# Two-hop relational graph attention over sorted edges, then a layer norm

A Trainium2 kernel in raw Bass, and a series of changes to it. Each change is traced through the code, then its result is given.

A first stage orders edges by key through transpose passes and writes types, marks, links and first indices to DRAM. Each of the two hops then runs `NGRP` groups of `CG` = 32 chunks, software-pipelined so that a step forms the logits of group g and the weighted sums of group g - 1. GpSimd gathers embedding rows into a two-slot `G`, the tensor engine fills `psX`, `psL` and `psY`, the Scalar engine takes exponentials, and the Vector engine reduces logits and accumulates into `acc`. A closing stage per hop handles `NS` parts of `NG` = 7 blocks: it divides the sums, adds them to `emb`, normalises, and in the final hop applies the layer norm to `res`. Within a block, order between engines comes from explicit semaphore counts.

## The inputs

The reference program's inputs, by name, type and shape:

~~~text
x: float32 [12500, 64]
src: int32 [212500]
dst: int32 [212500]
edge_type_64: int32 [212500]
L0_gnn_relation_emb: float32 [64, 64]
L0_gnn_W: float32 [128, 64]
~~~

## The kernel

This version passes the check below. Parts that the changes do not touch are left out, as marked.

~~~python
import concourse.bass as bass
from concourse import mybir
from contextlib import ExitStack
from itertools import count
def gnn_kernel(nc, x, src, dst, etype, rel, W, out):
    f32, i32, bf16, u16 = mybir.dt.float32, mybir.dt.int32, mybir.dt.bfloat16, mybir.dt.uint16
    ALU, ACT, AX = mybir.AluOpType, mybir.ActivationFunctionType, mybir.AxisListType
    L = 128
    N, D = x.shape
    E = src.shape[0]
    T = rel.shape[0]
    HOPS = 2
    NEG = -1.0e30
    V = D + 1
    NB = -(-(N + 1) // L)
    NP = NB * L
    WIDE = NP + L
    TOP = 14
    COLS = TOP * L
    RP, RC = 125, E // 125
    assert RP * RC == E and E + N <= L * COLS
    FC = COLS - RC
    assert L * FC <= N and N - L * FC <= RC
    KOFF = 128
    KMAX = N + 2 * KOFF
    CG = 32
    NGRP = -(-(E + N) // (L * CG))
    CHUNKS = NGRP * CG
    MW = 3 * L + 1
    tab = [nc.dram_tensor(f"rows{k}", [NP, D], f32, kind="Internal").ap() for k in range(HOPS)]
    types_lin = nc.dram_tensor("types_lin", [COLS * L], bf16, kind="Internal").ap()
    marks_d = nc.dram_tensor("marks_d", [COLS, MW], f32, kind="Internal").ap()
    firsts = nc.dram_tensor("firsts", [COLS], f32, kind="Internal").ap()
    lasts = nc.dram_tensor("lasts", [COLS + 1], f32, kind="Internal").ap()
    links_d = nc.dram_tensor("links", [NGRP, 2, CG], f32, kind="Internal").ap()
    first_ix = nc.dram_tensor("first_ix", [NGRP, CG], i32, kind="Internal").ap()
    ctx = ExitStack()
    with ctx:
        def sem(name):
            return ctx.enter_context(nc.semaphore(name))
        def sb(scope, name, shape, dt=f32):
            return scope.enter_context(nc.sbuf_tensor(name, shape, dt))
        def pb(scope, name, shape, dt=f32):
            return scope.enter_context(nc.psum_tensor(name, shape, dt))
        def reached(step, k):
            return not isinstance(step, int) or step >= k
        class Count:
            def __init__(self, eng, s, start=0):
                self.eng, self.sem, self.n = eng, s, start
            def mark(self, ins):
                ins.then_inc(self.sem, 1)
                self.n += 1
                return self.n
            def need(self, value):
                self.eng.wait_ge(self.sem, value)
            def link(self, ins):
                self.need(self.mark(ins))
# ... lines 58 to 64 left out
        PT = sb(ctx, "PT", [T, WIDE])
# ... lines 66 to 69 left out
        with ExitStack() as s0:
# ... lines 71 to 104 left out
            HALF = [(0, 8), (8, TOP)]
            PASSES = 2 * 11 + 1
            QB = -(-NB // 4)
# ... lines 108 to 118 left out
            def _(sp):
                sp.wait_ge(fill, 5)
                sp.dma_start(hraw[0:RP, 0:RC], src.rearrange("(p c) -> p c", c=RC)).then_inc(edges, 16)
                sp.dma_start(traw[0:RP, 0:RC], dst.rearrange("(p c) -> p c", c=RC)).then_inc(edges, 16)
                sp.dma_start(yraw[0:RP, 0:RC], etype.rearrange("(p c) -> p c", c=RC)).then_inc(edges, 16)
                sp.dma_start(w1[:, 0, :], W[D:2 * D, :]).then_inc(wloads, 16)
                sp.dma_start(w1[:, 1, :], W[0:D, :]).then_inc(wloads, 16)
                sp.dma_start(w1[0:T, 2, :], rel).then_inc(wloads, 16)
                sp.dma_start(xin[:, 0:NB - 1, :], x[0:(NB - 1) * L, :].rearrange("(b p) d -> p b d", p=L)).then_inc(xloads, 16)
                sp.dma_start(xin[0:N - (NB - 1) * L, NB - 1, :], x[(NB - 1) * L:N, :]).then_inc(xloads, 16)
                sp.wait_ge(xloads, 32)
                sp.dma_start(tab[0].rearrange("(b p) d -> p b d", p=L), xin[:, :, :]).then_inc(zrow, 16)
                sp.wait_ge(zrow, 16)
                sp.wait_ge(ends_ok, 1)
                sp.dma_start(firsts.rearrange("(a c) -> a c", a=1), headO[0:1, :]).then_inc(ends_out, 16)
                sp.dma_start(lasts[1:COLS + 1].rearrange("(a c) -> a c", a=1), headO[L - 1:L, :]).then_inc(ends_out, 16)
                sp.dma_start(lasts[0:1].rearrange("(a b) -> a b", b=1), none[:, :]).then_inc(ends_out, 16)
                sp.wait_ge(ends_out, 48)
                sp.dma_start(firstb[:, :], firsts[0:CHUNKS].partition_broadcast(L)).then_inc(first_in, 16)
                sp.dma_start(chain[:, 0, :], firsts[0:CHUNKS].rearrange("(g r) -> g r", r=CG)).then_inc(ends_in, 16)
                sp.dma_start(chain[:, 1, :], lasts[1:CHUNKS + 1].rearrange("(g r) -> g r", r=CG)).then_inc(ends_in, 16)
                sp.dma_start(chain[:, 2, :], lasts[0:CHUNKS].rearrange("(g r) -> g r", r=CG)).then_inc(ends_in, 16)
                sp.wait_ge(typ_ok, 1)
                sp.dma_start(types_lin.rearrange("(b p e) -> p b e", p=L, e=L), typb[:, :, :]).then_inc(metaw, 16)
                sp.wait_ge(marked, 1)
                sp.dma_start(marks_d.rearrange("(b p) w -> p b w", p=L), marks[:, :, :]).then_inc(metaw, 16)
                sp.wait_ge(chain_ok, 1)
                sp.dma_start(links_d, chain[:, 4:6, :]).then_inc(metaw, 16)
                sp.dma_start(first_ix, chix[:, :]).then_inc(metaw, 16)
                sp.wait_ge(metaw, 64)
            @block.gpsimd
            def _(gp):
                nc.gpsimd.iota(hraw[:, 0:RC], pattern=[[1, RC]], base=L * FC - RP * RC, channel_multiplier=RC).then_inc(fill, 1)
                nc.gpsimd.iota(hraw[:, RC:COLS], pattern=[[1, FC]], base=0, channel_multiplier=FC).then_inc(fill, 1)
                nc.gpsimd.memset(traw[:, :], N).then_inc(fill, 1)
                nc.gpsimd.memset(yraw[:, :], 0).then_inc(fill, 1)
                nc.gpsimd.memset(xin[:, NB - 1, :], 0.0).then_inc(fill, 1)
                nc.gpsimd.memset(onesq[:, :], 1.0).then_inc(const, 1)
                nc.gpsimd.memset(ones[:, :], 1.0).then_inc(const, 1)
                gp.wait_ge(const, 2)
                nc.gpsimd.affine_select(out=ident[:, :], in_=onesq[:, :], pattern=[[-1, L]], compare_op=ALU.is_equal,
                                        fill=0.0, base=0, channel_multiplier=1).then_inc(const, 1)
                nc.gpsimd.iota(pcol[:, :], pattern=[[0, 1]], base=0, channel_multiplier=1,
                               allow_small_or_imprecise_dtypes=True).then_inc(const, 1)
                nc.gpsimd.iota(iota[:, :], pattern=[[1, L]], base=0, channel_multiplier=0,
                               allow_small_or_imprecise_dtypes=True).then_inc(const, 1)
                nc.gpsimd.iota(pi[:, :], pattern=[[0, 1]], base=0, channel_multiplier=1).then_inc(const, 1)
            @block.tensor
            def _(pe):
                pe.wait_ge(const, 6)
                pe.wait_ge(wloads, 48)
                for k in range(3):
                    last = nc.tensor.transpose(psE[0:D, k * D:(k + 1) * D], w1[:, k, :], ident[0:D, 0:D])
                last.then_inc(w_tr, 1)
                pe.wait_ge(w_ev, 1)
                nc.tensor.matmul(psP[0:D, 0:T], wT[:, 1, :], wT[:, 2, :], start=True, stop=True)
                nc.tensor.matmul(psP[0:T, T:T + D], wT[:, 2, :], wT[:, 0, :], start=True, stop=True).then_inc(w_tr, 1)
                pe.wait_ge(xloads, 32)
                pe.wait_ge(w_ev, 3)
                for q in range(QB):
                    n = min(4, NB - 4 * q)
                    if q:
                        pe.wait_ge(pt_ev, q)
                    for k in range(n):
                        last = nc.tensor.transpose(psE[0:D, k * L:(k + 1) * L], xin[:, 4 * q + k, :], ident[:, :])
                    last.then_inc(pt_tr, 1)
                    pe.wait_ge(pt_ev, q + 1)
                    if q:
                        pe.wait_ge(pt_out, q)
                    nc.tensor.matmul(psP[:, 0:n * L], wqp[:, :], eT[:, 0:n * L], start=True, stop=True).then_inc(pt_mm, 1)
                pe.wait_ge(prep, 1)
                for n in range(PASSES):
                    for h, (b0, b1) in enumerate(HALF):
                        src_k = keys[PASS_BUF[n]]
                        pe.wait_ge(k_rdy, 2 * n + h + 1)
                        for b in range(b0, b1):
                            last = nc.tensor.transpose(psK[h][:, b - b0, :], src_k[:, b, :], identb[:, :])
                        last.then_inc(k_tr, 1)
                        pe.wait_ge(v_rdy, 2 * n + h + 1)
                        for b in range(b0, b1):
                            last = nc.tensor.transpose(psV[h][:, b - b0, :], pay[:, b, :], ident[:, :])
                        last.then_inc(v_tr, 1)
            @block.scalar
            def _(act):
                act.wait_ge(w_tr, 1)
                nc.scalar.copy(wT[:, :, :].rearrange("p k c -> p (k c)"), psE[0:D, 0:3 * D]).then_inc(w_ev, 1)
                act.wait_ge(w_tr, 2)
                nc.scalar.copy(wqp[:, :], psP[0:D, 0:T]).then_inc(w_ev, 1)
                nc.scalar.copy(v2[:, :], psP[0:T, T:T + D]).then_inc(w_ev, 1)
                for q in range(QB):
                    n = min(4, NB - 4 * q)
                    act.wait_ge(pt_tr, q + 1)
                    if q:
                        act.wait_ge(pt_mm, q)
                    nc.scalar.copy(eT[:, 0:n * L], psE[:, 0:n * L]).then_inc(pt_ev, 1)
                    act.wait_ge(pt_mm, q + 1)
                    nc.scalar.copy(PT[:, 4 * q * L:(4 * q + n) * L], psP[:, 0:n * L]).then_inc(pt_out, 1)
                for n in range(PASSES):
                    end = n == PASSES - 1
                    for h, (b0, b1) in enumerate(HALF):
                        act.wait_ge(k_tr, 2 * n + h + 1)
                        nc.scalar.copy(keys[PASS_BUF[n] ^ end][:, b0:b1, :], psK[h][:, 0:b1 - b0, :]).then_inc(k_ev, 1)
                        act.wait_ge(v_tr, 2 * n + h + 1)
                        nc.scalar.copy((payO if end else pay)[:, b0:b1, :], psV[h][:, 0:b1 - b0, :]).then_inc(v_ev, 1)
            @block.vector
            def _(dve):
# ... lines 225 to 281 left out
                def low_bit(bit, b0, b1):
                    y = 1 << bit
                    def side(k):
                        return lambda a: a[:, b0:b1, :].rearrange("p b (x two y) -> p (b x) two y", two=2, y=y)[:, :, k, :]
                    return (side(0), side(1), (b1 - b0) * L // 2, b0 * L // 2, y)
                def top_bit(bit, b0=0, b1=TOP):
                    if bit == 0:
                        def side(k):
                            return lambda a: a[:, b0:b1, :].rearrange("p (g two) c -> p g two c", two=2)[:, :, k, :]
                        return [(side(0), side(1), (b1 - b0) * L // 2, b0 * L // 2, L)], []
                    if bit == 1:
                        def side(k):
                            return lambda a: a[:, 0:12, :].rearrange("p (g two h) c -> p g two (h c)", two=2, h=2)[:, :, k, :]
# ... lines 295 to 299 left out
                def turn(views, halves):
                    at.need(max(kdone[h] for h in halves))
                    a = keys[state["buf"]]
                    for view, s, o in views:
                        part = view(a).bitcast(u16)
                        last = nc.vector.tensor_scalar(part, part, s, o, ALU.mult, ALU.add)
                    k = at.mark(last)
                    for h in halves:
                        kdone[h] = k
# ... lines 309 to 325 left out
                def hand(h):
                    at.need(max(kdone[h], vdone[h]))
                    dve.sem_inc(k_rdy, 1)
                    dve.sem_inc(v_rdy, 1)
                def take(h):
                    dve.wait_ge(k_ev, 2 * state["pass"] + h + 1)
                    dve.wait_ge(v_ev, 2 * state["pass"] + h + 1)
                def whole(pairs, rest=()):
                    compare(pairs, rest, (0, 1))
                    state["buf"] = 1 - state["buf"]
                def halves(make, first, after):
                    start = state["buf"]
                    for h, (b0, b1) in enumerate(HALF):
                        state["buf"] = start
                        if first:
                            take(h)
                        compare(make(b0, b1), (), (h,))
                        state["buf"] = 1 - start
                        if after:
                            after(h)
                    if first:
                        state["pass"] += 1
                def low_steps(n, flipped, after):
                    for bit in range(n - 1, -1, -1):
                        make = lambda b0, b1: [low_bit(bit, b0, b1)]
                        first, last = flipped and bit == n - 1, after is not None and bit == 0
                        if first or last:
                            halves(make, first, after if last else None)
                        else:
                            whole(make(0, TOP))
# ... lines 356 to 365 left out
                    def onward(h):
                        if 8 <= level + 1 <= 14:
                            turn(turned(level + 1, *HALF[h]), (h,))
                        hand(h)
# ... lines 370 to 398 left out
                at.link(nc.vector.tensor_tensor(offs[:, :], headO[:, 0:CHUNKS], firstb[:, :], ALU.subtract))
                dve_at["n"] = at.n
        bank = lambda scope, name, parts=L: pb(scope, name, [parts, 4 * L])
        gath = [[sem(f"gath{p}{j}") for j in range(4)] for p in range(2)]
        fpl, fdl, mtl, lkl = ([sem(f"{n}{p}") for p in range(2)] for n in ("fpl", "fdl", "mtl", "lkl"))
        tbl = [sem(f"tbl{p}") for p in range(2)]
        ix_ok, lr_ok, cst, acc0, oht_ok, x_ok, lg_ok, lt_ok, az_ok, row_ok, d_ok, col_ok, ae_ok, ar_ok, w_ok, ws_ok, sc_ok, y_ok, acc_ok = (sem(n) for n in (
            "ix_ok", "lr_ok", "cst", "acc0", "oht_ok", "x_ok", "lg_ok", "lt_ok", "az_ok", "row_ok", "d_ok", "col_ok", "ae_ok", "ar_ok", "w_ok", "ws_ok",
            "sc_ok", "y_ok", "acc_ok"))
        e_in = [sem(f"e_in{k}") for k in range(NB // 14)]
        n_tr, nrow, nsq, nsum, nroot, rooted, e_new, T_new, eT_new, m_new, p_new, tabw, n_out, y_out = (sem(n) for n in (
            "n_tr", "nrow", "nsq", "nsum", "nroot", "rooted", "e_new", "T_new", "eT_new", "m_new", "p_new", "tabw", "n_out", "y_out"))
        hop_n = sem("hop_n")
        pe_turns, dve_turns, pool_turns = sem("pe_turns"), sem("dve_turns"), sem("pool_turns")
        hop_at = {"n": 0}
        USES = [-(-NGRP // 2), NGRP // 2]
        PAIRS = (NGRP - 1) // 2
        assert NGRP % 2
        NG = 7
        NS = NB // NG
        serial = count()
        class Links:
            def __init__(self, eng, start):
                self.eng, self.n, self.base = eng, start, 0
            def __call__(self, ins):
                ins.then_inc(hop_n, 1)
                self.n += 1
                self.eng.wait_ge(hop_n, self.base + self.n)
        for hop in range(HOPS):
# ... lines 428 to 431 left out
            with ExitStack() as s2:
                G = sb(s2, f"G{hop}", [L, 2, CG, L + D])
# ... lines 434 to 459 left out
                def steps(eng, step, links=None, n=0):
                    step(0, 0, 0, True, False)
                    step(1, 1, 0, True, True)
                    step(2, 0, 1, True, True)
                    before = links.n if links else 0
                    with eng.Fori(1, PAIRS) as i:
                        if links:
                            links.base = (i - 1) * n
                        step(2 * i + 1, 1, i, True, True)
                        step(2 * i + 2, 0, i + 1, True, True)
                        if links:
                            assert links.n == before + n, links.n - before
                    if links:
                        links.n, links.base = before + (PAIRS - 1) * n, 0
                    step(NGRP, 1, PAIRS, False, True)
                HALVES = hop * (NGRP + 1), hop * NGRP
                O0 = hop * (4 * NGRP + 1)
                HL = CG // 2 * L
                @block.sync
                def _(sp):
                    sp.dma_start(tb[:, 0, :], types_lin[0:HL].partition_broadcast(T)).then_inc(tbl[0], 16)
                    def step(g, p, k, logits, sums):
                        if not logits:
                            return
                        if reached(g, 2):
                            sp.wait_ge(x_ok, C0 + CG * (g - 1))
                        sp.dma_start(fp[0:1, p, :], first_ix[bass.ds(g, 1), :]).then_inc(fpl[p], 16)
                        if reached(g, 1):
                            sp.wait_ge(oht_ok, O0 + 4 * g)
                        sp.dma_start(tb[:, 1, :], types_lin[bass.ds(g * 2 * HL + HL, HL)].partition_broadcast(T)).then_inc(tbl[1], 16)
                        if reached(g, 2):
                            sp.wait_ge(ar_ok, G0 + g - 1)
                        sp.dma_start(mt[:, p, :], marks_d[bass.ds(g * CG, CG), :]).then_inc(mtl[p], 16)
                        if reached(g, 2):
                            sp.wait_ge(d_ok, G0 + g - 1)
                        sp.dma_start(lk[0:1, p, :, :], links_d[bass.ds(g, 1), :, :]).then_inc(lkl[p], 16)
                        sp.wait_ge(oht_ok, O0 + 4 * g + 2)
                        sp.dma_start(tb[:, 0, :], types_lin[bass.ds(g * 2 * HL + 2 * HL, HL)].partition_broadcast(T)).then_inc(tbl[0], 16)
                        if reached(g, 2):
                            sp.wait_ge(acc_ok, C0 + CG * (g - 1))
                        sp.dma_start(fd[0:1, p, :], first_ix[bass.ds(g, 1), :]).then_inc(fdl[p], 16)
                    steps(sp, step)
                @block.gpsimd
                def _(gp):
                    def step(g, p, k, logits, sums):
                        if not logits:
                            return
                        for u in range(CG):
                            if u == 0:
                                gp.wait_ge(ix_ok, hop * (NGRP + 1) + g + 1)
                            if u % 8 == 0 and reached(g, 2):
                                gp.wait_ge(sc_ok, C0 + CG * (g - 2) + u + 8)
                            if u % 8 == 0:
                                gp.sem_inc(pool_turns, 1)
                            nc.gpsimd.indirect_dma_start(
                                G[:, p, u, L:L + D], None, tab[hop], bass.IndirectOffsetOnAxis(ap=ixs[:, p, u:u + 1], axis=0)).then_inc(gath[p][u // 8], 16)
                    steps(gp, step)
                @block.tensor
                def _(pe):
                    def step(g, p, k, logits, sums):
                        pq, q = 1 - p, g - 1
                        for u in range(CG):
                            if logits:
                                if u == 0:
                                    pe.wait_ge(fpl[p], 16 * (hop * USES[p] + k + 1))
                                if u % 8 == 0:
                                    pe.sem_inc(pe_turns, 1)
                                    regs = [pe.alloc_register(f"first{next(serial)}") for _ in range(8)]
                                    pe.reg_load(regs, fp[0:1, p, u:u + 8])
                                    first = [pe.snap(r, donate=True, min_val=0, max_val=WIDE - L) for r in regs]
                                    pe.wait_ge(oht_ok, O0 + 4 * g + u // 8 + 1)
                                if u % 2 == 0 and (reached(g, 1) or u >= 8):
                                    pe.wait_ge(lg_ok, C0 + CG * g + u - 6)
                                piece = oht[:, (u // 8) % 2, u % 8, :]
                                nc.tensor.matmul(psX[:, u % 8, 0:L], piece, PT[:, bass.ds(first[u % 8], L)], start=True, stop=True)
                                nc.tensor.matmul(psX[:, u % 8, L:L + D], piece, v2[:, :], start=True, stop=True).then_inc(x_ok, 1)
                            if not sums:
                                continue
                            if u == 0:
                                pe.wait_ge(lr_ok, G0 + q + 1)
                                if reached(g, 2):
                                    pe.wait_ge(ws_ok, G0 + q)
                                nc.tensor.transpose(psL[0:CG, 0:L], logit[:, pq, :], ident[:, :]).then_inc(lt_ok, 1)
                            if u == 4:
                                pe.wait_ge(az_ok, G0 + q + 1)
                                pe.sem_inc(pe_turns, 1)
                                nc.tensor.matmul(psL[0:1, L:L + CG], mx[:, 0:1], ident[0:CG, 0:CG], start=True, stop=True)
                                nc.tensor.matmul(psL[0:1, L + CG:L + 2 * CG], mx[:, L - 1:L], ident[0:CG, 0:CG], start=True, stop=True).then_inc(row_ok, 1)
                            if u == 7:
                                pe.wait_ge(d_ok, G0 + q + 1)
                                pe.sem_inc(pe_turns, 1)
                                nc.tensor.matmul(psL[0:CG, 192:193], ref[0:1, :], ones[0:1, 0:1], start=True, stop=True).then_inc(col_ok, 1)
                            if u == 9:
                                pe.wait_ge(ae_ok, G0 + q + 1)
                                pe.wait_ge(ar_ok, G0 + q + 1)
                                nc.tensor.matmul(psL[0:V, 224:224 + CG], ones[0:1, 0:V], arow[0:1, :], start=True, stop=True)
                                nc.tensor.transpose(psL[:, 256:256 + CG], arg[:, :], ident[0:CG, 0:CG]).then_inc(w_ok, 1)
                            for v in ((2 * (u - 12), 2 * (u - 12) + 1) if 12 <= u < 28 else ()):
                                pe.wait_ge(sc_ok, C0 + CG * q + v + 1)
                                if v % 4 == 0 and (reached(g, 2) or v >= 8):
                                    pe.wait_ge(acc_ok, C0 + CG * q + v - 4)
                                nc.tensor.matmul(psY[:, v % 8, :], wr[:, v // 16, v % 16, :], G[:, pq, v, 0:L], start=True, stop=True).then_inc(y_ok, 1)
                    steps(pe, step)
                @block.scalar
                def _(act):
                    nc.scalar.copy(psI[:, 0:L], iota[:, :]).then_inc(cst, 1)
                    def step(g, p, k, logits, sums):
                        if not sums:
                            return
                        pq, q = 1 - p, g - 1
                        act.wait_ge(d_ok, G0 + q + 1)
                        if reached(g, 2):
                            act.wait_ge(w_ok, G0 + q)
                        nc.scalar.activation(arow[:, :], dec[:, :], ACT.Exp).then_inc(ae_ok, 1)
                        act.wait_ge(w_ok, G0 + q + 1)
                        if reached(g, 3):
                            act.wait_ge(acc_ok, C0 + CG * (q - 1))
                        nc.scalar.activation(wS[:, pq, :], psL[:, 256:256 + CG], ACT.Exp)
                        nc.scalar.copy(aS[:, pq, :], psL[0:V, 224:224 + CG]).then_inc(ws_ok, 1)
                        act.wait_ge(ws_ok, G0 + q + 1)
                        for v in range(CG):
                            h = v // 16
                            if v % 16 == 0:
                                if reached(g, 2):
                                    act.wait_ge(y_ok, C0 + CG * (q - 1) + 16 * (h + 1))
                                nc.scalar.copy(wr[:, h, :, D], wS[:, pq, 16 * h:16 * h + 16])
                            nc.scalar.activation(wr[:, h, v % 16, 0:D], G[:, pq, v, L:L + D], ACT.Copy, scale=wS[:, pq, v:v + 1]).then_inc(sc_ok, 1)
                    steps(act, step)
                @block.vector
                def _(dve):
                    link = Links(dve, hop_at["n"])
                    def type_piece(piece, half, off, wait):
                        dve.wait_ge(tbl[half], wait)
                        nc.vector.tensor_scalar(oht[:, piece % 2, :, :].rearrange("t a e -> t (a e)"), tb[:, half, off:off + 8 * L],
                                                pcol[0:T, :], None, ALU.is_equal).then_inc(oht_ok, 1)
                    def step(g, p, k, logits, sums):
                        pq, q = 1 - p, g - 1
                        kq = k if p else k - 1
                        if sums:
                            dve.wait_ge(lg_ok, C0 + CG * g)
                            nc.vector.scalar_tensor_tensor(logit[:, pq, :], logit[:, pq, :], 0.2, logit[:, pq, :], ALU.mult, ALU.max).then_inc(lr_ok, 1)
                        if logits:
                            nc.vector.tensor_copy(ixs[:, 1 - p, :], ix[:, bass.ds(CG * g + CG, CG)]).then_inc(ix_ok, 1)
                        for u in range(CG):
                            if logits:
                                j = u // 8
                                if u % 8 == 0:
                                    if reached(g, 2):
                                        dve.wait_ge(y_ok, C0 + CG * (g - 2) + u + 8)
                                    link(nc.vector.tensor_tensor(
                                        G[:, p, u:u + 8, 0:L], psI[:, 0:L].unsqueeze(1).to_broadcast([L, 8, L]),
                                        offs[:, bass.ds(CG * g + u, 8)].unsqueeze(2).to_broadcast([L, 8, L]), ALU.is_equal))
                                    if reached(g, 1) or u >= 8:
                                        dve.wait_ge(x_ok, C0 + CG * g + u)
                                    if j < 3:
                                        type_piece(j + 1, (j + 1) // 2, (j + 1) % 2 * 8 * L, 16 * (HALVES[(j + 1) // 2] + g + 1))
# ... lines 616 to 618 left out
                                if u % 2 == 0:
                                    dve.wait_ge(x_ok, C0 + CG * g + u + 2)
                                nc.vector.tensor_tensor_reduce(junk[:, u % 8, :], psX[:, u % 8, 0:L + D], G[:, p, u, :], 1.0, 0.0,
                                                               ALU.mult, ALU.add, logit[:, p, u:u + 1]).then_inc(lg_ok, 1)
                            if not sums:
                                continue
                            if u == 1:
                                dve.wait_ge(lt_ok, G0 + q + 1)
                                dve.wait_ge(mtl[pq], 16 * (hop * USES[pq] + kq + 1))
                                link(nc.vector.tensor_tensor(lT[:, :], psL[0:CG, 0:L], mt[:, pq, 0:L], ALU.add))
# ... lines 629 to 632 left out
                            if u == 5:
                                dve.wait_ge(row_ok, G0 + q + 1)
                                dve.wait_ge(lkl[pq], 16 * (hop * USES[pq] + kq + 1))
                                link(nc.vector.tensor_copy(srow[:, 0:1], srow[:, CG:CG + 1]))
# ... lines 637 to 641 left out
                            if u == 8:
                                dve.wait_ge(col_ok, G0 + q + 1)
                                link(nc.vector.scalar_tensor_tensor(arg[:, :], mt[:, pq, L:2 * L], psL[0:CG, 192:193], mx[:, :], ALU.add, ALU.max))
                                nc.vector.tensor_tensor(arg[:, :], lT[:, :], arg[:, :], ALU.subtract).then_inc(ar_ok, 1)
                            for v in ((2 * (u - 14), 2 * (u - 14) + 1) if 14 <= u < 30 else ()):
                                if v == 0:
                                    dve.wait_ge(ws_ok, G0 + q + 1)
                                    dve.wait_ge(fdl[pq], 16 * (hop * USES[pq] + kq + 1))
                                if v % 8 == 0:
                                    dve.sem_inc(dve_turns, 1)
                                    regs = [dve.alloc_register(f"first{next(serial)}") for _ in range(8)]
                                    dve.reg_load(regs, fd[0:1, pq, v:v + 8])
                                    first = [dve.snap(r, donate=True, min_val=0, max_val=WIDE - L) for r in regs]
                                if v % 4 == 0:
                                    dve.wait_ge(y_ok, C0 + CG * q + v + 4)
                                if C0 or reached(g, 2) or v:
                                    dve.wait_ge(acc_ok, C0 + CG * q + v)
                                spot = acc[:, bass.ds(first[v % 8], L)]
                                nc.vector.scalar_tensor_tensor(spot, spot, aS[:, pq, v:v + 1], psY[:, v % 8, :], ALU.mult, ALU.add).then_inc(acc_ok, 1)
# ... lines 661 to 667 left out
            with ExitStack() as s3:
# ... lines 669 to 677 left out
                lots0 = NS * hop
                block = s3.enter_context(nc.Block())
                def part(g):
                    return slice(g * NG, (g + 1) * NG)
                def cols(g):
                    return slice(g * NG * L, (g + 1) * NG * L)
                @block.sync
                def _(sp):
                    tv = tab[hop].rearrange("(b p) d -> p b d", p=L)
                    for k in range(NS // 2):
                        two = slice(2 * k * NG, 2 * (k + 1) * NG)
                        sp.dma_start(emb[:, two, :], tv[:, two, :]).then_inc(e_in[k], 16)
                        if final:
                            sp.dma_start(res[:, two, :], tab[0].rearrange("(b p) d -> p b d", p=L)[:, two, :]).then_inc(e_in[k], 16)
                    for g in range(NS):
                        if not final:
                            sp.wait_ge(e_new, g + 1)
                            sp.dma_start(tab[1].rearrange("(b p) d -> p b d", p=L)[:, part(g), :], emb[:, part(g), :]).then_inc(tabw, 16)
                        else:
                            sp.wait_ge(n_out, g + 1)
                            full = min((g + 1) * NG, NB - 1)
                            sp.dma_start(out[g * NG * L:full * L, :].rearrange("(b p) d -> p b d", p=L), res[:, g * NG:full, :]).then_inc(y_out, 16)
                    if not final:
                        sp.wait_ge(tabw, 16 * NS)
                    else:
                        sp.dma_start(out[(NB - 1) * L:N, :], res[0:N - (NB - 1) * L, NB - 1, :]).then_inc(y_out, 16)
                        sp.wait_ge(y_out, 16 * (NS + 1))
                @block.tensor
                def _(pe):
                    def rows(g):
                        if g >= 2:
                            pe.wait_ge(nrow, hop * NS + g - 1)
                        for k in range(NG):
                            b = g * NG + k
                            last = nc.tensor.transpose(psR[:, g % 2, k * V:(k + 1) * V], acc[:, b * L:(b + 1) * L], ident[0:V, 0:V])
                        last.then_inc(n_tr, 1)
                    def table(g):
                        pe.wait_ge(e_new, g + 1)
                        if g:
                            pe.wait_ge(eT_new, g)
                        for k in range(NG):
                            last = nc.tensor.transpose(psE[:, k, :], emb[:, g * NG + k, :], ident[:, :])
                        last.then_inc(T_new, 1)
                        pe.wait_ge(eT_new, g + 1)
                        if g >= 2:
                            pe.wait_ge(p_new, g - 1)
                        flat = eTn[:, g % 2, :, :].rearrange("d k l -> d (k l)")
                        nc.tensor.matmul(psQ[:, g % 2, 0:4 * L], wqp[:, :], flat[:, 0:4 * L], start=True, stop=True)
                        nc.tensor.matmul(psQ[:, g % 2, 4 * L:NG * L], wqp[:, :], flat[:, 4 * L:NG * L], start=True, stop=True).then_inc(m_new, 1)
                    for g in range(NS):
                        rows(g)
                        if not final and g >= 2:
                            table(g - 2)
                    if not final:
                        table(NS - 2)
                        table(NS - 1)
                @block.scalar
                def _(act):
                    def square(g, lot, a):
                        act.wait_ge(nsq, lot + 1)
                        nc.scalar.activation(tmp[:, lot % 2, :, :], a[:, part(g), :], ACT.Square).then_inc(nsum, 1)
                    def root(g, lot, slot):
                        act.wait_ge(nroot, lot + 1)
                        nc.scalar.activation(st[:, slot + 1, part(g)], st[:, slot, part(g)], ACT.Sqrt).then_inc(rooted, 1)
                    def tables_out(g):
                        act.wait_ge(T_new, g + 1)
                        if g >= 2:
                            act.wait_ge(m_new, g - 1)
                        nc.scalar.copy(eTn[:, g % 2, :, :], psE[:, 0:NG, :]).then_inc(eT_new, 1)
                        act.wait_ge(m_new, g + 1)
                        nc.scalar.copy(PT[:, cols(g)], psQ[:, g % 2, 0:NG * L]).then_inc(p_new, 1)
                    for g in range(NS + 1):
                        if final:
                            if g:
                                square(g - 1, lots0 + 2 * g - 1, res)
                            if g < NS:
                                square(g, lots0 + 2 * g, emb)
                            if g:
                                root(g - 1, lots0 + 2 * g - 1, 5)
                            if g < NS:
                                root(g, lots0 + 2 * g, 1)
                        else:
                            if g < NS:
                                square(g, g, emb)
                                root(g, g, 1)
                            if g > 1:
                                tables_out(g - 2)
                    if not final:
                        tables_out(NS - 1)
                @block.vector
                def _(dve):
                    link = Links(dve, hop_at["n"])
                    def over(col, g):
                        return st[:, col, part(g)].unsqueeze(2).to_broadcast([L, NG, D])
                    def gather(g):
                        dve.wait_ge(n_tr, hop * NS + g + 1)
                        sums = psR[:, g % 2, 0:NG * V].rearrange("p (k v) -> p k v", v=V)
                        link(nc.vector.tensor_scalar(st[:, 8, part(g)], sums[:, :, D], 1.0e-30, None, ALU.max))
                        link(nc.vector.reciprocal(st[:, 0, part(g)], st[:, 8, part(g)]))
                        link(nc.vector.tensor_tensor(agg[:, g % 2, :, :], sums[:, :, 0:D], over(0, g), ALU.mult))
                        nc.vector.sem_inc(nrow, 1)
                        dve.wait_ge(e_in[g // 2], 48 if final else 16)
                        if final:
                            link(nc.vector.scalar_tensor_tensor(res[:, part(g), :], res[:, part(g), :], 2.5, emb[:, part(g), :], ALU.mult, ALU.add))
                        nc.vector.tensor_tensor(emb[:, part(g), :], emb[:, part(g), :], agg[:, g % 2, :, :], ALU.add).then_inc(nsq, 1)
                    def sum_up(g, lot, scale, low, op):
                        dve.wait_ge(nsum, lot + 1)
                        link(nc.vector.tensor_reduce(st[:, 3, part(g)], tmp[:, lot % 2, :, :], AX.X, ALU.add))
                        nc.vector.tensor_scalar(st[:, 5 if op == ALU.add else 1, part(g)], st[:, 3, part(g)], scale, low, ALU.mult, op).then_inc(nroot, 1)
                    def unit(g, lot):
                        dve.wait_ge(rooted, lot + 1)
                        link(nc.vector.reciprocal(st[:, 0, part(g)], st[:, 2, part(g)]))
                        nc.vector.tensor_tensor(emb[:, part(g), :], emb[:, part(g), :], over(0, g), ALU.mult).then_inc(e_new, 1)
                        if final:
                            dve.wait_ge(e_new, hop * NS + g + 1)
                            link(nc.vector.scalar_tensor_tensor(res[:, part(g), :], res[:, part(g), :], 0.5, emb[:, part(g), :], ALU.mult, ALU.add))
                    def center(g):
                        link(nc.vector.tensor_reduce(st[:, 4, part(g)], res[:, part(g), :], AX.X, ALU.add))
                        link(nc.vector.tensor_scalar(st[:, 4, part(g)], st[:, 4, part(g)], 1.0 / D, None, ALU.mult))
                        nc.vector.tensor_tensor(res[:, part(g), :], res[:, part(g), :], over(4, g), ALU.subtract).then_inc(nsq, 1)
                    def normal(g, lot):
                        dve.wait_ge(rooted, lot + 1)
                        link(nc.vector.reciprocal(st[:, 7, part(g)], st[:, 6, part(g)]))
                        nc.vector.tensor_tensor(res[:, part(g), :], res[:, part(g), :], over(7, g), ALU.mult).then_inc(n_out, 1)
                    if final:
                        for g in range(NS + 1):
                            lot = lots0 + 2 * g
                            if g < NS:
                                gather(g)
                            if g:
                                sum_up(g - 1, lot - 1, 1.0 / D, 1e-5, ALU.add)
                            if g < NS:
                                sum_up(g, lot, 1.0, 1e-24, ALU.max)
                            if g:
                                normal(g - 1, lot - 1)
                            if g < NS:
                                unit(g, lot)
                                center(g)
                    else:
                        for g in range(NS + 1):
                            if g < NS:
                                gather(g)
                            if g:
                                unit(g - 1, g - 1)
                            if g < NS:
                                sum_up(g, g, 1.0, 1e-24, ALU.max)
                    hop_at["n"] = link.n
            hops.close()
_INS = ["x", "src", "dst", "edge_type_64", "L0_gnn_relation_emb", "L0_gnn_W"]
def kernel(**inputs):
# ... lines 828 to 833 left out
    for name in _INS:
        a = _np.ascontiguousarray(inputs[name])
        arrays[f"in_{name}_dram"] = a
        args.append(nc.dram_tensor(f"in_{name}_dram", a.shape, _mybir.dt.from_np(a.dtype), kind="ExternalInput").ap())
    shape = inputs["x"].shape
    out = nc.dram_tensor("out_dram", shape, _mybir.dt.float32, kind="ExternalOutput").ap()
# ... lines 840 to 843 left out
~~~

## The check

Each version is built for the chip and then run in the instruction-level simulator with its race detector on. The run must end, and the outputs must be finite and agree with the reference within bounds. A version can fail by a data race (a PSUM bank conflict among them), a semaphore race, a deadlock, NaN or inf, wrong values, a read of memory that it has not written, or a refusal by the build. The simulator fills memory that was never written with NaN and refuses most reads of bytes that still belong to an earlier tile.

## Change 1, to the kernel above

~~~diff
--- before.py
+++ after.py
@@ -406,10 +406,9 @@
             "ix_ok", "lr_ok", "cst", "acc0", "oht_ok", "x_ok", "lg_ok", "lt_ok", "az_ok", "row_ok", "d_ok", "col_ok", "ae_ok", "ar_ok", "w_ok", "ws_ok",
             "sc_ok", "y_ok", "acc_ok"))
         e_in = [sem(f"e_in{k}") for k in range(NB // 14)]
-        n_tr, nrow, nsq, nsum, nroot, rooted, e_new, T_new, eT_new, m_new, p_new, tabw, n_out, y_out = (sem(n) for n in (
-            "n_tr", "nrow", "nsq", "nsum", "nroot", "rooted", "e_new", "T_new", "eT_new", "m_new", "p_new", "tabw", "n_out", "y_out"))
+        n_tr, nrow, nsq, nsum, nroot, e_new, T_new, eT_new, m_new, p_new, tabw, n_out, y_out = (sem(n) for n in (
+            "n_tr", "nrow", "nsq", "nsum", "nroot", "e_new", "T_new", "eT_new", "m_new", "p_new", "tabw", "n_out", "y_out"))
         hop_n = sem("hop_n")
-        pe_turns, dve_turns, pool_turns = sem("pe_turns"), sem("dve_turns"), sem("pool_turns")
         hop_at = {"n": 0}
         USES = [-(-NGRP // 2), NGRP // 2]
         PAIRS = (NGRP - 1) // 2
@@ -509,8 +508,6 @@
                                 gp.wait_ge(ix_ok, hop * (NGRP + 1) + g + 1)
                             if u % 8 == 0 and reached(g, 2):
                                 gp.wait_ge(sc_ok, C0 + CG * (g - 2) + u + 8)
-                            if u % 8 == 0:
-                                gp.sem_inc(pool_turns, 1)
                             nc.gpsimd.indirect_dma_start(
                                 G[:, p, u, L:L + D], None, tab[hop], bass.IndirectOffsetOnAxis(ap=ixs[:, p, u:u + 1], axis=0)).then_inc(gath[p][u // 8], 16)
                     steps(gp, step)
@@ -523,7 +520,6 @@
                                 if u == 0:
                                     pe.wait_ge(fpl[p], 16 * (hop * USES[p] + k + 1))
                                 if u % 8 == 0:
-                                    pe.sem_inc(pe_turns, 1)
                                     regs = [pe.alloc_register(f"first{next(serial)}") for _ in range(8)]
                                     pe.reg_load(regs, fp[0:1, p, u:u + 8])
                                     first = [pe.snap(r, donate=True, min_val=0, max_val=WIDE - L) for r in regs]
@@ -542,12 +538,10 @@
                                 nc.tensor.transpose(psL[0:CG, 0:L], logit[:, pq, :], ident[:, :]).then_inc(lt_ok, 1)
                             if u == 4:
                                 pe.wait_ge(az_ok, G0 + q + 1)
-                                pe.sem_inc(pe_turns, 1)
                                 nc.tensor.matmul(psL[0:1, L:L + CG], mx[:, 0:1], ident[0:CG, 0:CG], start=True, stop=True)
                                 nc.tensor.matmul(psL[0:1, L + CG:L + 2 * CG], mx[:, L - 1:L], ident[0:CG, 0:CG], start=True, stop=True).then_inc(row_ok, 1)
                             if u == 7:
                                 pe.wait_ge(d_ok, G0 + q + 1)
-                                pe.sem_inc(pe_turns, 1)
                                 nc.tensor.matmul(psL[0:CG, 192:193], ref[0:1, :], ones[0:1, 0:1], start=True, stop=True).then_inc(col_ok, 1)
                             if u == 9:
                                 pe.wait_ge(ae_ok, G0 + q + 1)
@@ -648,7 +642,6 @@
                                     dve.wait_ge(ws_ok, G0 + q + 1)
                                     dve.wait_ge(fdl[pq], 16 * (hop * USES[pq] + kq + 1))
                                 if v % 8 == 0:
-                                    dve.sem_inc(dve_turns, 1)
                                     regs = [dve.alloc_register(f"first{next(serial)}") for _ in range(8)]
                                     dve.reg_load(regs, fd[0:1, pq, v:v + 8])
                                     first = [dve.snap(r, donate=True, min_val=0, max_val=WIDE - L) for r in regs]
@@ -737,8 +730,8 @@
                         act.wait_ge(nsq, lot + 1)
                         nc.scalar.activation(tmp[:, lot % 2, :, :], a[:, part(g), :], ACT.Square).then_inc(nsum, 1)
                     def root(g, lot, slot):
-                        act.wait_ge(nroot, lot + 1)
-                        nc.scalar.activation(st[:, slot + 1, part(g)], st[:, slot, part(g)], ACT.Sqrt).then_inc(rooted, 1)
+                        act.wait_ge(nroot, 2 * lot + 1)
+                        nc.scalar.activation(st[:, slot + 1, part(g)], st[:, slot, part(g)], ACT.Sqrt).then_inc(nroot, 1)
                     def tables_out(g):
                         act.wait_ge(T_new, g + 1)
                         if g >= 2:
@@ -785,7 +778,7 @@
                         link(nc.vector.tensor_reduce(st[:, 3, part(g)], tmp[:, lot % 2, :, :], AX.X, ALU.add))
                         nc.vector.tensor_scalar(st[:, 5 if op == ALU.add else 1, part(g)], st[:, 3, part(g)], scale, low, ALU.mult, op).then_inc(nroot, 1)
                     def unit(g, lot):
-                        dve.wait_ge(rooted, lot + 1)
+                        dve.wait_ge(nroot, 2 * lot + 2)
                         link(nc.vector.reciprocal(st[:, 0, part(g)], st[:, 2, part(g)]))
                         nc.vector.tensor_tensor(emb[:, part(g), :], emb[:, part(g), :], over(0, g), ALU.mult).then_inc(e_new, 1)
                         if final:
@@ -796,7 +789,7 @@
                         link(nc.vector.tensor_scalar(st[:, 4, part(g)], st[:, 4, part(g)], 1.0 / D, None, ALU.mult))
                         nc.vector.tensor_tensor(res[:, part(g), :], res[:, part(g), :], over(4, g), ALU.subtract).then_inc(nsq, 1)
                     def normal(g, lot):
-                        dve.wait_ge(rooted, lot + 1)
+                        dve.wait_ge(nroot, 2 * lot + 2)
                         link(nc.vector.reciprocal(st[:, 7, part(g)], st[:, 6, part(g)]))
                         nc.vector.tensor_tensor(res[:, part(g), :], res[:, part(g), :], over(7, g), ALU.mult).then_inc(n_out, 1)
                     if final:
~~~

The change deletes the semaphores `pe_turns`, `dve_turns` and `pool_turns` with their increments, and folds `rooted` into `nroot`, which the Vector and Scalar engines now both increment. Two things are to be checked: whether the remaining waits order everything that the removed increments stood beside, and whether `nroot` reaches the value awaited in `unit` and `normal` only after `root` has finished that lot.

`pe.sem_inc(pe_turns, 1)`, `dve.sem_inc(dve_turns, 1)` and `gp.sem_inc(pool_turns, 1)` raise counters and wait for nothing; the diff deletes their declarations too. The waits beside them stay: `ix_ok` and `sc_ok` before the indirect DMAs, `fpl` and `fdl` before the register loads, `az_ok` and `d_ok` before the small matmuls. That place holds.

Hop 0 adds two counts to `nroot` for each of `NS` lots, so the final hop starts at 2·NS with `lots0` = NS. At g = 0, `sum_up` and `root` of lot NS bring 2·NS + 2, which `unit` awaits. At g = 1 the Vector engine runs `sum_up` for lot NS + 1 and for lot NS + 2 before `normal(g - 1, lot - 1)`: the count is 2·NS + 4 with no new `root`.

`normal` awaits `2 * lot + 2` for lot NS + 1, again 2·NS + 4. From the Scalar engine the second `sum_up` needs only `nsum` of `square(g, lots0 + 2 * g, emb)`, which the Scalar engine issues ahead of `root(g - 1, lots0 + 2 * g - 1, 5)`. The wait can therefore pass on the Vector engine's own increment, and `reciprocal` can read `st[:, 6, part(g)]` before `Sqrt` has written it.

Verdict: it fails with a semaphore race.

Result: the version failed with a semaphore race.

~~~text
SemaphoreRace: DVE (I-13943) waits for semaphore $176 nroot >= 32, which can be met by Activation (I-13789) (incremented it to 32) and also by DVE (I-13941) (incremented it to 33): on hardware the wait may pass after either.
~~~

## Change 2, to the kernel above

This one passes the check and is taken as given; later changes start from it.

~~~diff
--- before.py
+++ after.py
@@ -509,8 +509,6 @@
                                 gp.wait_ge(ix_ok, hop * (NGRP + 1) + g + 1)
                             if u % 8 == 0 and reached(g, 2):
                                 gp.wait_ge(sc_ok, C0 + CG * (g - 2) + u + 8)
-                            if u % 8 == 0:
-                                gp.sem_inc(pool_turns, 1)
                             nc.gpsimd.indirect_dma_start(
                                 G[:, p, u, L:L + D], None, tab[hop], bass.IndirectOffsetOnAxis(ap=ixs[:, p, u:u + 1], axis=0)).then_inc(gath[p][u // 8], 16)
                     steps(gp, step)
@@ -523,7 +521,6 @@
                                 if u == 0:
                                     pe.wait_ge(fpl[p], 16 * (hop * USES[p] + k + 1))
                                 if u % 8 == 0:
-                                    pe.sem_inc(pe_turns, 1)
                                     regs = [pe.alloc_register(f"first{next(serial)}") for _ in range(8)]
                                     pe.reg_load(regs, fp[0:1, p, u:u + 8])
                                     first = [pe.snap(r, donate=True, min_val=0, max_val=WIDE - L) for r in regs]
~~~

## Change 3, on top of change 2

~~~diff
--- before.py
+++ after.py
@@ -405,11 +405,9 @@
         ix_ok, lr_ok, cst, acc0, oht_ok, x_ok, lg_ok, lt_ok, az_ok, row_ok, d_ok, col_ok, ae_ok, ar_ok, w_ok, ws_ok, sc_ok, y_ok, acc_ok = (sem(n) for n in (
             "ix_ok", "lr_ok", "cst", "acc0", "oht_ok", "x_ok", "lg_ok", "lt_ok", "az_ok", "row_ok", "d_ok", "col_ok", "ae_ok", "ar_ok", "w_ok", "ws_ok",
             "sc_ok", "y_ok", "acc_ok"))
-        e_in = [sem(f"e_in{k}") for k in range(NB // 14)]
-        n_tr, nrow, nsq, nsum, nroot, rooted, e_new, T_new, eT_new, m_new, p_new, tabw, n_out, y_out = (sem(n) for n in (
-            "n_tr", "nrow", "nsq", "nsum", "nroot", "rooted", "e_new", "T_new", "eT_new", "m_new", "p_new", "tabw", "n_out", "y_out"))
+        n_tr, e_in, x_in, nrow, nsq, nsum, nroot, e_new, T_new, eT_new, m_new, p_new, tabw, n_out, y_out = (sem(n) for n in (
+            "n_tr", "e_in", "x_in", "nrow", "nsq", "nsum", "nroot", "e_new", "T_new", "eT_new", "m_new", "p_new", "tabw", "n_out", "y_out"))
         hop_n = sem("hop_n")
-        pe_turns, dve_turns, pool_turns = sem("pe_turns"), sem("dve_turns"), sem("pool_turns")
         hop_at = {"n": 0}
         USES = [-(-NGRP // 2), NGRP // 2]
         PAIRS = (NGRP - 1) // 2
@@ -539,12 +537,10 @@
                                 nc.tensor.transpose(psL[0:CG, 0:L], logit[:, pq, :], ident[:, :]).then_inc(lt_ok, 1)
                             if u == 4:
                                 pe.wait_ge(az_ok, G0 + q + 1)
-                                pe.sem_inc(pe_turns, 1)
                                 nc.tensor.matmul(psL[0:1, L:L + CG], mx[:, 0:1], ident[0:CG, 0:CG], start=True, stop=True)
                                 nc.tensor.matmul(psL[0:1, L + CG:L + 2 * CG], mx[:, L - 1:L], ident[0:CG, 0:CG], start=True, stop=True).then_inc(row_ok, 1)
                             if u == 7:
                                 pe.wait_ge(d_ok, G0 + q + 1)
-                                pe.sem_inc(pe_turns, 1)
                                 nc.tensor.matmul(psL[0:CG, 192:193], ref[0:1, :], ones[0:1, 0:1], start=True, stop=True).then_inc(col_ok, 1)
                             if u == 9:
                                 pe.wait_ge(ae_ok, G0 + q + 1)
@@ -645,7 +641,6 @@
                                     dve.wait_ge(ws_ok, G0 + q + 1)
                                     dve.wait_ge(fdl[pq], 16 * (hop * USES[pq] + kq + 1))
                                 if v % 8 == 0:
-                                    dve.sem_inc(dve_turns, 1)
                                     regs = [dve.alloc_register(f"first{next(serial)}") for _ in range(8)]
                                     dve.reg_load(regs, fd[0:1, pq, v:v + 8])
                                     first = [dve.snap(r, donate=True, min_val=0, max_val=WIDE - L) for r in regs]
@@ -681,11 +676,10 @@
                 @block.sync
                 def _(sp):
                     tv = tab[hop].rearrange("(b p) d -> p b d", p=L)
-                    for k in range(NS // 2):
-                        two = slice(2 * k * NG, 2 * (k + 1) * NG)
-                        sp.dma_start(emb[:, two, :], tv[:, two, :]).then_inc(e_in[k], 16)
+                    for g in range(NS):
+                        sp.dma_start(emb[:, part(g), :], tv[:, part(g), :]).then_inc(e_in, 16)
                         if final:
-                            sp.dma_start(res[:, two, :], tab[0].rearrange("(b p) d -> p b d", p=L)[:, two, :]).then_inc(e_in[k], 16)
+                            sp.dma_start(res[:, part(g), :], tab[0].rearrange("(b p) d -> p b d", p=L)[:, part(g), :]).then_inc(x_in, 16)
                     for g in range(NS):
                         if not final:
                             sp.wait_ge(e_new, g + 1)
@@ -734,8 +728,8 @@
                         act.wait_ge(nsq, lot + 1)
                         nc.scalar.activation(tmp[:, lot % 2, :, :], a[:, part(g), :], ACT.Square).then_inc(nsum, 1)
                     def root(g, lot, slot):
-                        act.wait_ge(nroot, lot + 1)
-                        nc.scalar.activation(st[:, slot + 1, part(g)], st[:, slot, part(g)], ACT.Sqrt).then_inc(rooted, 1)
+                        act.wait_ge(nroot, 2 * lot + 1)
+                        nc.scalar.activation(st[:, slot + 1, part(g)], st[:, slot, part(g)], ACT.Sqrt).then_inc(nroot, 1)
                     def tables_out(g):
                         act.wait_ge(T_new, g + 1)
                         if g >= 2:
@@ -773,8 +767,9 @@
                         link(nc.vector.reciprocal(st[:, 0, part(g)], st[:, 8, part(g)]))
                         link(nc.vector.tensor_tensor(agg[:, g % 2, :, :], sums[:, :, 0:D], over(0, g), ALU.mult))
                         nc.vector.sem_inc(nrow, 1)
-                        dve.wait_ge(e_in[g // 2], 48 if final else 16)
+                        dve.wait_ge(e_in, 16 * (hop * NS + g + 1))
                         if final:
+                            dve.wait_ge(x_in, 16 * (g + 1))
                             link(nc.vector.scalar_tensor_tensor(res[:, part(g), :], res[:, part(g), :], 2.5, emb[:, part(g), :], ALU.mult, ALU.add))
                         nc.vector.tensor_tensor(emb[:, part(g), :], emb[:, part(g), :], agg[:, g % 2, :, :], ALU.add).then_inc(nsq, 1)
                     def sum_up(g, lot, scale, low, op):
@@ -782,7 +777,7 @@
                         link(nc.vector.tensor_reduce(st[:, 3, part(g)], tmp[:, lot % 2, :, :], AX.X, ALU.add))
                         nc.vector.tensor_scalar(st[:, 5 if op == ALU.add else 1, part(g)], st[:, 3, part(g)], scale, low, ALU.mult, op).then_inc(nroot, 1)
                     def unit(g, lot):
-                        dve.wait_ge(rooted, lot + 1)
+                        dve.wait_ge(nroot, 2 * lot + 2)
                         link(nc.vector.reciprocal(st[:, 0, part(g)], st[:, 2, part(g)]))
                         nc.vector.tensor_tensor(emb[:, part(g), :], emb[:, part(g), :], over(0, g), ALU.mult).then_inc(e_new, 1)
                         if final:
@@ -793,7 +788,7 @@
                         link(nc.vector.tensor_scalar(st[:, 4, part(g)], st[:, 4, part(g)], 1.0 / D, None, ALU.mult))
                         nc.vector.tensor_tensor(res[:, part(g), :], res[:, part(g), :], over(4, g), ALU.subtract).then_inc(nsq, 1)
                     def normal(g, lot):
-                        dve.wait_ge(rooted, lot + 1)
+                        dve.wait_ge(nroot, 2 * lot + 2)
                         link(nc.vector.reciprocal(st[:, 7, part(g)], st[:, 6, part(g)]))
                         nc.vector.tensor_tensor(res[:, part(g), :], res[:, part(g), :], over(7, g), ALU.mult).then_inc(n_out, 1)
                     if final:
~~~

The change removes the remaining turn counters, loads `emb` and `res` one part at a time on the single semaphores `e_in` and `x_in`, and folds `rooted` into `nroot`. Two things are to be checked: whether each wait on `e_in` and `x_in` implies that the part about to be read has landed, and whether each `nroot` wait in `unit` and `normal` implies that lot's `root` has finished.

In hop 0 the sync engine issues `NS` loads in a row, `sp.dma_start(emb[:, part(g), :], tv[:, part(g), :]).then_inc(e_in, 16)`, with no wait between them. Each spans 128 partitions, so 16 DMA engines each post one of its 16 counts. `gather(0)` waits for 16 on `e_in` and then adds into `emb[:, part(0), :]`.

The Trainium skill's page "DMA: Bandwidth & Descriptors" says that the engines finish independently, and that with two DMAs in flight on one semaphore the later one's early completions can fill the earlier one's count. Here fifteen counts from part 0 and one from a later part make 16, so the Vector engine can read rows of part 0 that have not landed. `x_in` has the same form in the final hop.

On `nroot`, in every final-hop round with a `normal` but the last, `normal` awaits `2 * lot + 2` after the Vector engine has already posted `sum_up` for lot + 1, so that count can stand in for the missing `root`. This second fault needs the final hop, because hop 0 runs `unit(g - 1, g - 1)` before `sum_up(g, g, 1.0, 1e-24, ALU.max)`. The `e_in` wait of hop 0 is met first and breaks there.

Verdict: it fails with a semaphore race.

Result: the version failed with a semaphore race.

~~~text
SemaphoreRace: DVE (I-8836) waits for semaphore $166 e_in >= 16, which can be met by SP (I-8365) (incremented it to 16) and also by SP (I-8373) (incremented it to 144): on hardware the wait may pass after either.
~~~

## Change 4, on top of change 2

~~~diff
--- before.py
+++ after.py
@@ -539,12 +539,10 @@
                                 nc.tensor.transpose(psL[0:CG, 0:L], logit[:, pq, :], ident[:, :]).then_inc(lt_ok, 1)
                             if u == 4:
                                 pe.wait_ge(az_ok, G0 + q + 1)
-                                pe.sem_inc(pe_turns, 1)
                                 nc.tensor.matmul(psL[0:1, L:L + CG], mx[:, 0:1], ident[0:CG, 0:CG], start=True, stop=True)
                                 nc.tensor.matmul(psL[0:1, L + CG:L + 2 * CG], mx[:, L - 1:L], ident[0:CG, 0:CG], start=True, stop=True).then_inc(row_ok, 1)
                             if u == 7:
                                 pe.wait_ge(d_ok, G0 + q + 1)
-                                pe.sem_inc(pe_turns, 1)
                                 nc.tensor.matmul(psL[0:CG, 192:193], ref[0:1, :], ones[0:1, 0:1], start=True, stop=True).then_inc(col_ok, 1)
                             if u == 9:
                                 pe.wait_ge(ae_ok, G0 + q + 1)
@@ -734,8 +732,8 @@
                         act.wait_ge(nsq, lot + 1)
                         nc.scalar.activation(tmp[:, lot % 2, :, :], a[:, part(g), :], ACT.Square).then_inc(nsum, 1)
                     def root(g, lot, slot):
-                        act.wait_ge(nroot, lot + 1)
-                        nc.scalar.activation(st[:, slot + 1, part(g)], st[:, slot, part(g)], ACT.Sqrt).then_inc(rooted, 1)
+                        act.wait_ge(nroot, 2 * lot + 1)
+                        nc.scalar.activation(st[:, slot + 1, part(g)], st[:, slot, part(g)], ACT.Sqrt).then_inc(nroot, 1)
                     def tables_out(g):
                         act.wait_ge(T_new, g + 1)
                         if g >= 2:
@@ -782,7 +780,7 @@
                         link(nc.vector.tensor_reduce(st[:, 3, part(g)], tmp[:, lot % 2, :, :], AX.X, ALU.add))
                         nc.vector.tensor_scalar(st[:, 5 if op == ALU.add else 1, part(g)], st[:, 3, part(g)], scale, low, ALU.mult, op).then_inc(nroot, 1)
                     def unit(g, lot):
-                        dve.wait_ge(rooted, lot + 1)
+                        dve.wait_ge(nroot, 2 * lot + 2)
                         link(nc.vector.reciprocal(st[:, 0, part(g)], st[:, 2, part(g)]))
                         nc.vector.tensor_tensor(emb[:, part(g), :], emb[:, part(g), :], over(0, g), ALU.mult).then_inc(e_new, 1)
                         if final:
@@ -793,7 +791,7 @@
                         link(nc.vector.tensor_scalar(st[:, 4, part(g)], st[:, 4, part(g)], 1.0 / D, None, ALU.mult))
                         nc.vector.tensor_tensor(res[:, part(g), :], res[:, part(g), :], over(4, g), ALU.subtract).then_inc(nsq, 1)
                     def normal(g, lot):
-                        dve.wait_ge(rooted, lot + 1)
+                        dve.wait_ge(nroot, 2 * lot + 2)
                         link(nc.vector.reciprocal(st[:, 7, part(g)], st[:, 6, part(g)]))
                         nc.vector.tensor_tensor(res[:, part(g), :], res[:, part(g), :], over(7, g), ALU.mult).then_inc(n_out, 1)
                     if final:
~~~

The change removes the two `pe_turns` increments before the small matmuls into `psL` and folds `rooted` into `nroot`, which both `sum_up` and `root` now increment. Two things are to be checked: whether the waits on `az_ok` and `d_ok` alone order those matmuls after the writes of `mx` and `ref`, and whether the `nroot` value awaited in `normal` requires the same lot's `root`.

`pe.wait_ge(az_ok, G0 + q + 1)` still stands directly before the two matmuls that read `mx`, and `pe.wait_ge(d_ok, G0 + q + 1)` directly before the one that reads `ref`. Both values are one per group. The deleted `pe.sem_inc(pe_turns, 1)` lay between wait and matmul and held nothing back. That place loses no order.

Take `normal(g - 1, lot - 1)` in the final hop with g below `NS`, where it awaits 2·(lot - 1) + 2 = 2·lot on `nroot`. In the same round the Vector engine has already run `sum_up` for lot - 1 and for lot, so `sum_up` has posted lots 0 to lot: lot + 1 counts. `root` has posted lots 0 to lot - 2: lot - 1 counts. The total is 2·lot without the `root` of lot - 1.

Nothing ties the later `sum_up` to that `root`: it waits on `nsum` from `square(g, lots0 + 2 * g, emb)`, which precedes `root(g - 1, lots0 + 2 * g - 1, 5)` on the Scalar engine. From g = 1, the first round with a `normal`, to g = NS - 1, either engine's increment can satisfy the wait, and `reciprocal` can read `st[:, 6, part(g)]` unwritten.

Verdict: it fails with a semaphore race.

Result: the version failed with a semaphore race.

~~~text
SemaphoreRace: DVE (I-13983) waits for semaphore $176 nroot >= 32, which can be met by Activation (I-13829) (incremented it to 32) and also by DVE (I-13981) (incremented it to 33): on hardware the wait may pass after either.
~~~
